# A change to a kernel

A Trainium2 kernel in raw Bass. Each change is traced through the code before it is run; then its result is given, and at the end why.

## The inputs

The reference program's inputs, by name, type and shape:

~~~text
x: float32 [6250, 256]
src: int32 [100000]
dst: int32 [100000]
L0_gnn_W_in: float32 [256, 256]
L0_gnn_b_in: float32 [256]
L0_gnn_W_agg: float32 [3, 256, 256]
L0_gnn_W_self: float32 [3, 256, 256]
L0_gnn_b_hid: float32 [3, 256]
L0_gnn_W_out: float32 [256, 256]
L0_gnn_b_out: float32 [256]
L0_ffn_router_w1: float32 [256, 128]
L0_ffn_router_b1: float32 [128]
L0_ffn_router_w2: float32 [128, 6]
L0_ffn_router_b2: float32 [6]
L0_ffn_expert_w1: float32 [6, 256, 256]
L0_ffn_expert_b1: float32 [6, 256]
L0_ffn_expert_w2: float32 [6, 256, 256]
L0_ffn_expert_b2: float32 [6, 256]
L0_ffn_expert_w3: float32 [6, 256, 256]
L0_ffn_expert_b3: float32 [6, 256]
~~~

## The kernel

This version passes the check below. Parts that the changes do not touch are left out, as marked.

~~~python
from contextlib import ExitStack
import concourse.bass as bass
from concourse import mybir
ACT = mybir.ActivationFunctionType
ALU = mybir.AluOpType
AX = mybir.AxisListType
F32 = mybir.dt.float32
F16 = mybir.dt.float16
I32 = mybir.dt.int32
P = 128
NODES = 6250
EDGES = 100000
C = 256
KC = C // P
LAYERS = 3
EXPERTS = 6
TOP_K = 2
EPS = 1e-5
NT = -(-NODES // P)
BODY = 7
BODIES = NT // BODY
PAIRS = [(0, 2), (2, 4), (4, 6), (6, 7)]
NPAIR = len(PAIRS)
COLS = 784
SLOTS = EDGES // P + NT + 3
RING = 17
STEPS = SLOTS // RING
HALF = 9
HALVES = [(0, HALF), (HALF, RING)]
AW = C + 1
PERM = 8
PW = SLOTS + 1
CUT = 512
SORT_STEPS = 28
PE_COLS = 448
SC_COLS = COLS - PE_COLS
SC_RING = SC_COLS // SORT_STEPS
SC_HALF = SC_RING // 2
# ... lines 39 to 44 stand in the diff
    return b % 2 if b < BODY - 1 else 2
T_BANK = [0, 1, 0, 1]
M_BANK = [2, 3, 4, 2]
G_BANK = [5, 6, 7, 5]
def t_freed(n, q):
    return n * NPAIR + (0 if q < 2 else q - 1)
def gnn_moe(nc, x, tgt, gat, w_in, b_in, w_agg, w_self, b_hid, w_out, b_out,
            r_w1, r_b1, r_w2, r_b2, e_w1, e_b1, e_w2, e_b2, e_w3, e_b3, out):
# ... lines 53 to 58 stand in the diff
        def sb(name, shape, dt=F32):
            return ctx.enter_context(nc.sbuf_tensor(name, shape, dt))
        def sem(name):
            return ctx.enter_context(nc.semaphore(name))
        banks = [ctx.enter_context(nc.psum_tensor(f"bank{k}", [P, CUT], F32)) for k in range(8)]
        acc = sb("acc", [P, NT * AW])
        selfp = sb("selfp", [P, NT * C])
        hT_all = sb("hT_all", [P, NT * C])
        gath = sb("gath", [P, RING * AW])
        onehot = sb("onehot", [P, RING * P])
        misc = sb("misc", [P, BODY * C])
        tables = sb("tables", [P, 2 * SLOTS])
        idx_ring = sb("idx_ring", [P, RING], I32)
        wg = sb("wg", [P, (LAYERS + 1) * KC * C])
        ws = sb("ws", [P, LAYERS * KC * C])
# ... lines 74 to 80 stand in the diff
        eps_t = sb("eps_t", [P, 1])
        rdeg = sb("rdeg", [P, NT])
        mv = sb("mv", [P, NT * 2])
        rstd = sb("rstd", [P, NT])
        nmr = sb("nmr", [P, NT])
        cnt = sb("cnt", [P, NT])
        base = sb("base", [P, NT])
        run_i = sb("run_i", [NT, 1], I32)
# ... lines 89 to 95 stand in the diff
        u_ring = gath[:, 0:BODY * C]
        g_ring = gath[:, BODY * C:2 * BODY * C]
        hT_ring = onehot[:, 0:BODY * C]
        u3 = u_ring.rearrange("p (t c) -> p t c", c=C)
# ... lines 100 to 135 left out
        dec_bi, dec_ci, scattered_recs = (v.bitcast(I32) for v in (dec_b, dec_c, dec_e))
        AFTER = 11 * COLS
        sc_slot, sc_rec, sc_temp, sc_pad = (
            selfp[:, AFTER + r * SC_COLS:AFTER + (r + 1) * SC_COLS].bitcast(I32) for r in range(4))
# ... lines 140 to 162 stand in the diff
        lg3, gt3, rk3, bt3 = (v.rearrange("p (t e) -> p t e", e=EXPERTS)
                              for v in (logits, gates, rank, beat))
        top3 = topv.unsqueeze(2)
        weights_in = sem("weights_in")
# ... lines 167 to 180 left out
        pos_added = sem("pos_added")
# ... lines 182 to 193 left out
        u_ready = sem("u_ready")
        t_done = sem("t_done")
        t_evac = sem("t_evac")
        m_done = sem("m_done")
        m_evac = sem("m_evac")
        g_done = sem("g_done")
        g_evac = sem("g_evac")
        g_stored = sem("g_stored")
        g_free = sem("g_free")
        h_kept = sem("h_kept")
# ... lines 204 to 206 left out
        gathered = [sem(f"gathered{b}") for b in range(RING)]
        ticks = {eng: sem(f"ticks_{name}")
# ... lines 209 to 216 left out
        ffn_weights = sem("ffn_weights")
        x_reloaded = sem("x_reloaded")
        y_loaded = sem("y_loaded")
        xy_used = sem("xy_used")
        x2_ready = sem("x2_ready")
        rh_done = sem("rh_done")
        rh_ready = sem("rh_ready")
        lg_done = sem("lg_done")
# ... lines 225 to 250 stand in the diff
            sp.dma_start(edge_s, gat.rearrange("(p c) -> p c", p=P)).then_inc(edges_in, 16)
            for i in range(BODIES):
                sp.dma_start(acc3[:, i * BODY:(i + 1) * BODY, 0:C],
# ... lines 254 to 262 left out
            sp.dma_start(wg4[:, LAYERS], w_out.rearrange("(k p) c -> p k c", p=P))\
                .then_inc(weights_in, 16)
            with nc.allow_non_contiguous_dma(reason="biases, one per partition"):
                sp.dma_start(bias_in[:, :], b_in.rearrange("(k p) -> p k", p=P))\
# ... lines 267 to 275 stand in the diff
                sp.wait_ge(g_stored, n * 16 + 16)
                sp.sem_inc(g_free, 1)
            sp.wait_ge(acc_zeroed, 1)
            by_slot = rec_dram[0:P * SLOTS, :].rearrange("(p c) a -> p (c a)", p=P)
            sp.dma_start(by_slot, acc[:, 0:SLOTS].bitcast(I32)).then_inc(table_cleared, 16)
# ... lines 281 to 286 left out
            with sp.Fori(0, LAYERS) as l:
                with sp.Fori(0, BODIES) as i:
                    store_g(i, l * BODIES + i + BODIES)
# ... lines 290 to 303 stand in the diff
            with sp.Fori(0, BODIES) as i:
                sp.wait_ge(xy_used, CREDIT + i)
# ... lines 306 to 314 stand in the diff
            pool.iota(iota_f[:, :], [[1, P]], base=0, channel_multiplier=0,
                      allow_small_or_imprecise_dtypes=True).then_inc(consts, 1)
            pool.iota(iota_h, [[1, PW]], base=0, channel_multiplier=0,
                      allow_small_or_imprecise_dtypes=True).then_inc(consts, 1)
            pool.memset(zeros[:, :], 0.0).then_inc(consts, 1)
            pool.memset(eps_t[:, :], EPS).then_inc(consts, 1)
            pool.memset(ones, 1.0).then_inc(consts, 1)
            pool.memset(ident[:, :], 0.0).then_inc(consts, 1)
            pool.wait_ge(consts, 6)
            pool.affine_select(out=ident[:, :], in_=ident[:, :], compare_op=ALU.not_equal, fill=1.0,
                               base=0, pattern=[[-1, P]], channel_multiplier=1).then_inc(consts, 1)
            pool.affine_select(out=lower, in_=ones, compare_op=ALU.is_gt, fill=0.0,
                               base=0, pattern=[[1, P]], channel_multiplier=-1).then_inc(consts, 1)
            pool.affine_select(out=lower_eq, in_=ones[:, 0:NT], compare_op=ALU.is_ge, fill=0.0,
                               base=0, pattern=[[1, NT]], channel_multiplier=-1).then_inc(consts, 1)
            def zero_sums(i, n):
                pool.wait_ge(u_ready, n * BODY + BODY)
                pool.tensor_copy(acc[:, bass.ds(i * (BODY * AW), BODY * AW)],
                                 zeros[:, 0:1].to_broadcast([P, BODY * AW])).then_inc(acc_zeroed, 1)
# ... lines 334 to 351 left out
            with pool.Fori(0, LAYERS) as l:
# ... lines 353 to 355 left out
                with pool.Fori(0, STEPS) as i:
                    n = l * STEPS + i
                    for b in range(RING):
# ... lines 359 to 362 left out
                        go(pool, summed, n * RING + (b + 1))
                        pool.indirect_dma_start(
                            gath3[:, b, 0:C], None, g_dram,
                            bass.IndirectOffsetOnAxis(ap=idx_ring[:, b:b + 1], axis=0))\
# ... lines 367 to 372 stand in the diff
            act.wait_ge(var_ready, 1)
            act.activation(rstd[:, :], mv3[:, :, 1], ACT.Sqrt, bias=eps_t[:, 0:1])\
                .then_inc(std_ready, 1)
            act.wait_ge(weights_in, 16 * (2 + 2 * LAYERS + 2))
            def evac_g(n):
                act.wait_ge(g_free, CREDIT + n)
                for q, (a, z) in enumerate(PAIRS):
                    act.wait_ge(g_done, NPAIR * n + (q + 1))
                    act.copy(g_ring[:, a * C:z * C], banks[G_BANK[q]][:, 0:(z - a) * C])\
                        .then_inc(g_evac, 1)
            def keep_h(i, n, ready):
                go(act, ready, CREDIT + NPAIR * n + NPAIR)
                act.copy(hT_all[:, bass.ds(i * (BODY * C), BODY * C)], hT_ring).then_inc(h_kept, 1)
# ... lines 386 to 388 left out
            with act.Fori(0, BODIES) as i:
                act.wait_ge(t_done, CREDIT + i * NPAIR)
                for b in range(BODY):
                    act.activation(u3[:, b], acc[:, bass.ds(i * (BODY * AW) + b * AW, C)],
                                   ACT.Identity, bias=nmr[:, bass.ds(i * BODY + b, 1)],
                                   scale=rstd[:, bass.ds(i * BODY + b, 1)]).then_inc(u_ready, 1)
# ... lines 395 to 407 left out
            def fill_half(h, step):
                ring = slice(h * SC_HALF, (h + 1) * SC_HALF)
                at = bass.ds(step * SC_RING + h * SC_HALF, SC_HALF)
# ... lines 411 to 420 left out
            with act.Fori(0, LAYERS) as l:
                act.wait_ge(h_kept, CREDIT + l * BODIES + BODIES)
                with act.Fori(0, STEPS) as i:
# ... lines 424 to 428 left out
                    act.copy(hT_self, hT_all[:, bass.ds(i * C, C)]).then_inc(selfT_ready, 1)
# ... lines 430 to 433 left out
                    act.copy(selfp[:, bass.ds(i * C, C)], banks[5][:, 0:C]).then_inc(self_evac, 1)
                with act.Fori(0, BODIES) as i:
                    n = l * BODIES + i + BODIES
                    act.wait_ge(h_kept, CREDIT + n)
                    for q, (a, z) in enumerate(PAIRS):
                        go(act, t_done, CREDIT + n * NPAIR + (q + 1))
                        for k in range(KC):
                            ins = act.activation(hr4[:, a:z, k],
                                                 by_tile(banks[T_BANK[q]], z - a)[:, :, k],
                                                 ACT.Relu, bias=bias_hid[:, bass.ds(l * KC + k, 1)])
                        ins.then_inc(t_evac, 1)
                    keep_h(i, n, t_evac)
                    evac_g(n)
            act.wait_ge(var_ready, 2)
# ... lines 448 to 458 stand in the diff
                for h in range(2):
                    act.wait_ge(rh_done, i * 2 + (h + 1))
                    act.activation(rhT[:, h * FH:(h + 1) * FH], banks[5 + h][:, 0:FH], ACT.Relu,
                                   bias=rb1).then_inc(rh_ready, 1)
# ... lines 463 to 481 stand in the diff
            pe.sem_inc(summed, RING)
            for semaphore in credited:
                pe.sem_inc(semaphore, CREDIT)
# ... lines 485 to 492 left out
            def transposes(n):
                for q, (a, z) in enumerate(PAIRS):
                    pe.wait_ge(u_ready, n * BODY + z)
                    pe.wait_ge(t_evac, CREDIT + t_freed(n, q))
                    for t in range(a, z):
                        for k in range(KC):
                            at = ((t - a) * KC + k) * P
                            ins = pe.transpose(banks[T_BANK[q]][:, at:at + P],
                                               u3[:, t, k * P:(k + 1) * P], ident[:, :])
                    ins.then_inc(t_done, 1)
# ... lines 503 to 517 left out
            with pe.Fori(0, BODIES) as i:
                transposes(i)
                for q, (a, z) in enumerate(PAIRS):
                    pe.wait_ge(t_evac, CREDIT + i * NPAIR + (q + 1))
                    pe.wait_ge(m_evac, CREDIT + i * NPAIR + (1 if q == 3 else 0))
                    for t in range(a, z):
                        for m in range(KC):
                            at = ((t - a) * KC + m) * P
# ... lines 526 to 536 left out
            with pe.Fori(0, PE_COLS // PERM) as i:
                for b in range(PERM):
                    pe.wait_ge(p_ready, i * PERM + (b + 2))
                    for part in range(2):
                        for k, (a, z) in enumerate(SPLIT):
                            ins = pe.matmul(banks[2 * part + k][:, 0:z - a], p_lo[:, b, part],
                                            p_hi[:, b, a:z], start=False, stop=False,
                                            skip_group_check=True)
# ... lines 545 to 578 left out
            pe.wait_ge(ffn_weights, 16 * FFN_LOADS)
            pe.wait_ge(g_evac, CREDIT + NPAIR * BODIES * (LAYERS + 1))
            with pe.Fori(0, BODIES) as i:
                n = i + (LAYERS + 1) * BODIES
                for q, (a, z) in enumerate(PAIRS):
                    pe.wait_ge(u_ready, n * BODY + z)
                    pe.wait_ge(t_evac, CREDIT + t_freed(n, q))
                    for t in range(a, z):
                        for k in range(KC):
                            at = (k * (z - a) + t - a) * P
                            ins = pe.transpose(banks[T_BANK[q]][:, at:at + P],
                                               f_ring[:, t, k * P:(k + 1) * P], ident[:, :])
                    ins.then_inc(t_done, 1)
                pe.wait_ge(t_evac, CREDIT + n * NPAIR + NPAIR)
                pe.wait_ge(rh_ready, CREDIT + i * 2)
# ... lines 594 to 600 stand in the diff
                pe.wait_ge(lg_evac, CREDIT + i)
                for t in range(BODY):
# ... lines 603 to 645 stand in the diff
            def link(ins):
                steps[0] += 1
                ins.then_inc(dve_step, 1)
                dve.wait_ge(dve_step, steps[0])
# ... lines 650 to 760 left out
            with dve.Fori(0, LAYERS) as l:
# ... lines 762 to 764 left out
                with dve.Fori(0, STEPS) as i:
                    n = l * STEPS + i
                    _, nodes = nc.values_load_multi_w_load_instructions(
                        slot_node[:, bass.ds(i * RING, RING)], engines=(mybir.EngineType.DVE,),
                        min_val=0, max_val=NT - 1,
                        skip_runtime_bounds_check_because="the table was cut to this range")
# ... lines 771 to 791 left out
                with dve.Fori(0, BODIES) as i:
                    n = l * BODIES + i + BODIES
                    dve.wait_ge(t_done, CREDIT + n * NPAIR)
                    for b in range(BODY):
                        nc.vector.scalar_tensor_tensor(
# ... lines 797 to 799 left out
                            ALU.mult, ALU.add).then_inc(u_ready, 1)
            dve.wait_ge(ffn_weights, 16 * FFN_LOADS)
            with dve.Fori(0, BODIES) as i:
                here = x2_all[:, bass.ds(i * BODY, BODY), :]
                dve.wait_ge(x_reloaded, i * 16 + 16)
                dve.wait_ge(y_loaded, i * 16 + 16)
                nc.vector.tensor_tensor(here, x_in, y_in, ALU.add).then_inc(xy_used, 1)
                dve.wait_ge(xy_used, CREDIT + i + 1)
# ... lines 808 to 810 left out
            dve.wait_ge(x2_ready, BODIES)
            row_stats(lambda t: x2_all[:, t])
            link(row_scales(2))
# ... lines 814 to 819 stand in the diff
                                            nmr[:, bass.ds(i * BODY + b, 1)],
                                            ALU.mult, ALU.add).then_inc(u_ready, 1)
                dve.wait_ge(lg_done, CREDIT + i + 1)
                nc.vector.tensor_tensor(lg3[:, bass.ds(i * BODY, BODY), :],
# ... lines 824 to 826 left out
                                        ALU.add).then_inc(lg_evac, 1)
            wide = top3.to_broadcast([P, NT, EXPERTS])
            dve.wait_ge(lg_evac, CREDIT + BODIES)
            link(nc.vector.tensor_reduce(topv, lg3, AX.X, ALU.max))
            nc.vector.tensor_tensor(gt3, lg3, wide, ALU.subtract).then_inc(soft_in, 1)
# ... lines 832 to 836 left out
            for o in range(EXPERTS):
# ... lines 838 to 843 left out
                if o < EXPERTS - 1:
                    r = EXPERTS - 1 - o
                    link(nc.vector.tensor_tensor(bt3[:, :, o + 1:],
                                                 gt3[:, :, o:o + 1].to_broadcast([P, NT, r]),
# ... lines 848 to 853 stand in the diff
            dve.wait_ge(soft_exp, 2)
            link(nc.vector.tensor_tensor(gates, gates, rank, ALU.mult))
# ... lines 856 to 882 stand in the diff
           L0_ffn_expert_b2, L0_ffn_expert_w3, L0_ffn_expert_b3):
    import numpy as np
    import concourse.bacc as bacc
# ... lines 886 to 912 left out
~~~

## The check

Each version is built for the chip and then run in the instruction-level simulator with its race detector on. The run must end, and the outputs must be finite and agree with the reference within bounds. A version can fail by a data race, a semaphore race, a deadlock, NaN or inf, wrong values, a read of memory that it has not written, or a refusal by the build. The simulator fills memory that was never written with NaN and refuses most reads of bytes that still belong to an earlier tile.

## Change 1, to the kernel above

~~~diff
--- before.py
+++ after.py
@@ -39,6 +39,15 @@
 assert PE_COLS % PERM == 0 and SC_COLS == SORT_STEPS * 2 * SC_HALF
 assert NT == BODIES * BODY == STEPS and SLOTS == STEPS * RING and COLS % PERM == 0
 FH = BODY * P // 2
+ITEMS = TOP_K * NT
+UNROLL = 8
+EHALF = UNROLL // 2
+ETILES = -(-(ITEMS + EXPERTS - 1) // UNROLL) * UNROLL
+ESTEPS = ETILES // UNROLL
+ROWS = TOP_K * NT * P
+EROW = 7
+WEXP = 3 * KC * C + 2 * KC + C
+WBUFS = 4
 def bank_of(b):
     return b % 4 if b < RING - 1 else 4
 def cum_of(b):
@@ -53,6 +62,10 @@
     g_dram = nc.dram_tensor("g_rows", [NT * P, C], F32, kind="Internal").ap()
     g_tiles = g_dram.rearrange("(t p) c -> p t c", p=P)
     rec_dram = nc.dram_tensor("records", [P * SLOTS + P * COLS, 1], I32, kind="Internal").ap()
+    f_dram = nc.dram_tensor("features", [NT * P, C], F32, kind="Internal").ap()
+    f_tiles = f_dram.rearrange("(t p) c -> p t c", p=P)
+    y_dram = nc.dram_tensor("expert_rows", [ROWS + ETILES * P, C], F32, kind="Internal").ap()
+    y_tiles = y_dram[0:ROWS, :].rearrange("(k t p) c -> p k t c", k=TOP_K, p=P)
     x_tiles = x.rearrange("(t p) c -> p t c", p=P)
     out_tiles = out.rearrange("(t p) c -> p t c", p=P)
     with ExitStack() as ctx:
@@ -74,7 +87,6 @@
         win = sb("win", [P, KC * C])
         bias_in = sb("bias_in", [P, KC])
         bias_hid = sb("bias_hid", [P, LAYERS * KC])
-        bias_e = sb("bias_e", [P, 2 * EXPERTS * KC])
         ident = sb("ident", [P, P])
         iota_f = sb("iota_f", [P, P])
         zeros = sb("zeros", [P, 1])
@@ -89,7 +101,6 @@
         run_j = sb("run_j", [NT, 1], I32)
         run_tiles = sb("run_tiles", [NT, 1])
         run_end = sb("run_end", [NT, 1])
-        w_body = sb("w_body", [P, BODY * EXPERTS])
         acc3 = acc[:, :].rearrange("p (t c) -> p t c", c=AW)
         gath3 = gath[:, :].rearrange("p (t c) -> p t c", c=AW)
         onehot3 = onehot[:, :].rearrange("p (t c) -> p t c", c=P)
@@ -140,23 +151,48 @@
         sc_ring = selfp[:, AFTER + 4 * SC_COLS:AFTER + 4 * SC_COLS + 2 * SC_RING].bitcast(I32)
         slot_ring, rec_ring = sc_ring[:, 0:SC_RING], sc_ring[:, SC_RING:2 * SC_RING]
         x2_all = selfp[:, :].rearrange("p (t c) -> p t c", c=C)
-        fT_all = hT_all[:, :].rearrange("p (k n) -> p k n", k=KC)
-        EW = KC * C
-        ew = acc[:, 0:EXPERTS * 3 * EW].rearrange("p (w e k c) -> p w e k c", w=3, e=EXPERTS, k=KC)
-        EXTRA = EXPERTS * 3 * EW
-        f_ring = acc[:, EXTRA:EXTRA + BODY * C].rearrange("p (t c) -> p t c", c=C)
-        rhT = acc[:, EXTRA + BODY * C:EXTRA + BODY * C + BODY * P]
-        h1T = gath[:, 0:BODY * C].rearrange("p (k n) -> p k n", k=KC)
-        h2T = gath[:, BODY * C:2 * BODY * C].rearrange("p (k n) -> p k n", k=KC)
+        experts = acc[:, 0:EXPERTS * WEXP]
+        ex3 = experts.rearrange("p (e c) -> p e c", e=EXPERTS)
+        f_ring = acc[:, EXPERTS * WEXP:EXPERTS * WEXP + BODY * C].rearrange("p (t c) -> p t c", c=C)
         x_in, y_in = u3, g3
-        be4 = bias_e[:, :].rearrange("p (w e k) -> p w e k", w=2, e=EXPERTS)
+        rhT = gath[:, 0:BODY * P]
+        f_in = [gath[:, b * C:(b + 1) * C] for b in range(UNROLL)]
+        y_out = [gath[:, (UNROLL + b) * C:(UNROLL + b + 1) * C] for b in range(UNROLL)]
+        taken = [0]
+        def room(words, parts=P):
+            a = taken[0]
+            taken[0] += words
+            assert taken[0] <= NT * C
+            return hT_all[0:parts, a:a + words]
+        fT_ring = hT_all[:, 0:BODY * C]
+        wbuf = [room(WEXP) for _ in range(WBUFS)]
+        fT, h1T, h2T = ([room(KC * P) for _ in range(2)] for _ in range(3))
+        item_lo = [room(P) for _ in range(EROW)]
+        item_hi = [room(ETILES) for _ in range(EROW)]
+        chosen, ranked = (room(EXPERTS * ITEMS) for _ in range(2))
+        ch3, ra3 = (v.rearrange("p (e j) -> p e j", e=EXPERTS) for v in (chosen, ranked))
+        item_no, eslot_lo, eslot_hi = (room(ITEMS) for _ in range(3))
+        eslot_i, etemp_i = (room(ITEMS).bitcast(I32) for _ in range(2))
+        gate = [room(NT) for _ in range(TOP_K)]
+        item_i, node_i, pad_i, etest_i = (room(ETILES).bitcast(I32) for _ in range(4))
+        pairs_in = hT_all[:, 0:4 * BODY * C].rearrange("p (b k t c) -> p b k t c", b=2, k=TOP_K, c=C)
         bout_t = onehot[:, 0:C]
         rw1 = onehot[:, C:C + KC * P].rearrange("p (k c) -> p k c", k=KC)
         rw2 = onehot[:, 2 * C:2 * C + EXPERTS]
         rb2 = onehot[:, 2 * C + EXPERTS:2 * C + 2 * EXPERTS]
         rb1 = onehot[:, 2 * C + 2 * EXPERTS:2 * C + 2 * EXPERTS + 1]
-        wT = onehot[0:EXPERTS, 3 * C:3 * C + BODY * P]
-        b3_t = onehot[0:EXPERTS, 3 * C + BODY * P:4 * C + BODY * P]
+        e_lower = onehot[:, 3 * C:3 * C + P]
+        e_ones = onehot[:, 3 * C + P:3 * C + 2 * P]
+        e_at = 3 * C + 2 * P
+        e_lower_eq, ecnt, ebase = (onehot[:, e_at + r * EXPERTS:e_at + (r + 1) * EXPERTS]
+                                   for r in range(3))
+        e_at += 3 * EXPERTS
+        node_ring, item_ring = (onehot[:, e_at + r * UNROLL:e_at + (r + 1) * UNROLL].bitcast(I32)
+                                for r in range(2))
+        e_at += 2 * UNROLL
+        e_past = onehot[0:EXPERTS, e_at:e_at + ETILES]
+        tile_expert = onehot[0:1, e_at + ETILES:e_at + 2 * ETILES].bitcast(I32)
+        e_wide = onehot[0:EXPERTS, e_at + 2 * ETILES:e_at + 2 * ETILES + P]
         NE = NT * EXPERTS
         logits, gates, rank, beat = (misc[:, r * NE:(r + 1) * NE] for r in range(4))
         topv = misc[:, 4 * NE:4 * NE + NT]
@@ -225,26 +261,46 @@
         lg_evac = sem("lg_evac")
         soft_in = sem("soft_in")
         soft_exp = sem("soft_exp")
-        w_ready = sem("w_ready")
-        wT_done = sem("wT_done")
-        wT_ready = sem("wT_ready")
-        h_done = sem("h_done")
-        h_evac = sem("h_evac")
+        f_stored = sem("f_stored")
+        f_free = sem("f_free")
+        e_consts = sem("e_consts")
+        ecnt_ready = sem("ecnt_ready")
+        experts_counted = sem("experts_counted")
+        e_sizes = sem("e_sizes")
+        ebase_sum = sem("ebase_sum")
+        item_ready = sem("item_ready")
+        item_used = sem("item_used")
+        tables_ready = sem("tables_ready")
+        rows_copied = sem("rows_copied")
+        items_copied = sem("items_copied")
+        fx_done = sem("fx_done")
+        fx_ready = sem("fx_ready")
+        words_ready = sem("words_ready")
+        h1_done = sem("h1_done")
+        h1_ready = sem("h1_ready")
+        h2_done = sem("h2_done")
+        h2_ready = sem("h2_ready")
         y_done = sem("y_done")
-        y_added = sem("y_added")
+        y_ready = sem("y_ready")
+        y_scattered = [sem(f"y_scattered{h}") for h in range(2)]
+        y_free = [sem(f"y_free{h}") for h in range(2)]
+        pairs_loaded = [sem(f"pairs_loaded{b}") for b in range(2)]
+        first_added = sem("first_added")
+        body_done = sem("body_done")
         out_stored = sem("out_stored")
         CREDIT = 1
-        credited = (pos_added, xy_used, t_done, t_evac, h_kept, g_free, self_done, lg_done, g_evac,
-                    m_evac, self_evac, rh_ready, lg_evac, h_evac, wT_done)
+        credited = (pos_added, f_free, y_free[0], y_free[1], xy_used, t_done, t_evac, h_kept, g_free, self_done, lg_done, g_evac,
+                    m_evac, self_evac, rh_ready, lg_evac, first_added, body_done)
         N_CONSTS = 9
-        FFN_EARLY = 3
-        FFN_LOADS = FFN_EARLY + 3 * EXPERTS + 5
+        FFN_LOADS = 5 * EXPERTS + 1 + 5
         SPLIT = ((0, CUT), (CUT, SLOTS))
-        WT_PARTS = ((0, 4), (4, BODY))
         block = ctx.enter_context(nc.Block())
         def go(eng, semaphore, value):
             eng.wait_ge(semaphore, value)
             eng.sem_inc(ticks[eng], 1)
+        def after(eng, semaphore, value):
+            if not isinstance(value, int) or value > 0:
+                eng.wait_ge(semaphore, value)
         @block.sync
         def _(sp):
             sp.dma_start(edge_t, tgt.rearrange("(p c) -> p c", p=P)).then_inc(edges_in, 16)
@@ -267,9 +323,6 @@
                     .then_inc(weights_in, 16)
                 sp.dma_start(bias_hid[:, :], b_hid.rearrange("l (k p) -> p (l k)", p=P))\
                     .then_inc(weights_in, 16)
-                for w, b in enumerate((e_b1, e_b2)):
-                    sp.dma_start(bias_e[:, w * EXPERTS * KC:(w + 1) * EXPERTS * KC],
-                                 b.rearrange("e (k p) -> p (e k)", p=P)).then_inc(ffn_weights, 16)
             def store_g(i, n):
                 sp.wait_ge(g_evac, CREDIT + NPAIR * n + NPAIR)
                 sp.dma_start(g_tiles[:, bass.ds(i * BODY, BODY), :], g3).then_inc(g_stored, 16)
@@ -290,14 +343,22 @@
             sp.wait_ge(acc_zeroed, BODIES * (LAYERS + 1))
             for w, src in enumerate((e_w1, e_w2, e_w3)):
                 for e in range(EXPERTS):
-                    sp.dma_start(ew[:, w, e], src[e].rearrange("(k p) c -> p k c", p=P))\
-                        .then_inc(ffn_weights, 16)
+                    sp.dma_start(ex3[:, e, w * KC * C:(w + 1) * KC * C]
+                                 .rearrange("p (k c) -> p k c", k=KC),
+                                 src[e].rearrange("(k p) c -> p k c", p=P)).then_inc(ffn_weights, 16)
+            with nc.allow_non_contiguous_dma(reason="biases, one per partition"):
+                for w, b in enumerate((e_b1, e_b2)):
+                    at = 3 * KC * C + w * KC
+                    for e in range(EXPERTS):
+                        sp.dma_start(ex3[:, e, at:at + KC], b[e].rearrange("(k p) -> p k", p=P))\
+                            .then_inc(ffn_weights, 16)
+            sp.dma_start(ex3[:, :, WEXP - C:WEXP], e_b3.unsqueeze(0).to_broadcast([P, EXPERTS, C]))\
+                .then_inc(ffn_weights, 16)
             sp.wait_ge(g_stored, 16 * BODIES * (LAYERS + 1))
             sp.wait_ge(h_kept, CREDIT + BODIES * (LAYERS + 1))
             sp.dma_start(rw1, r_w1.rearrange("(k p) c -> p k c", p=P)).then_inc(ffn_weights, 16)
             with nc.allow_non_contiguous_dma(reason="a bias, one per partition"):
                 sp.dma_start(rb1, r_b1.rearrange("(p a) -> p a", a=1)).then_inc(ffn_weights, 16)
-            sp.dma_start(b3_t, e_b3).then_inc(ffn_weights, 16)
             sp.dma_start(rw2, r_w2).then_inc(ffn_weights, 16)
             sp.dma_start(rb2, r_b2.unsqueeze(0).to_broadcast([P, EXPERTS])).then_inc(ffn_weights, 16)
             sp.dma_start(bout_t, b_out.unsqueeze(0).to_broadcast([P, C])).then_inc(ffn_weights, 16)
@@ -306,9 +367,30 @@
                 sp.dma_start(x_in, x_tiles[:, bass.ds(i * BODY, BODY), :]).then_inc(x_reloaded, 16)
                 sp.dma_start(y_in, g_tiles[:, bass.ds(i * BODY, BODY), :]).then_inc(y_loaded, 16)
             with sp.Fori(0, BODIES) as i:
-                sp.wait_ge(y_added, (i + 1) * (NPAIR * (EXPERTS + 1)) + NPAIR)
-                sp.dma_start(out_tiles[:, bass.ds(i * BODY, BODY), :],
-                             x2_all[:, bass.ds(i * BODY, BODY), :]).then_inc(out_stored, 16)
+                sp.wait_ge(u_ready, (i + (LAYERS + 1) * BODIES) * BODY + BODY)
+                sp.dma_start(f_tiles[:, bass.ds(i * BODY, BODY), :], f_ring).then_inc(f_stored, 16)
+                sp.wait_ge(f_stored, i * 16 + 16)
+                sp.sem_inc(f_free, 1)
+            with sp.Fori(0, ESTEPS) as i:
+                for h in range(2):
+                    sp.wait_ge(y_scattered[h], i * (16 * EHALF) + 16 * EHALF)
+                    sp.sem_inc(y_free[h], 1)
+            def load_pairs(i, b):
+                for k in range(TOP_K):
+                    sp.dma_start(pairs_in[:, b, k], y_tiles[:, k, i * BODY:(i + 1) * BODY, :])\
+                        .then_inc(pairs_loaded[b], 16)
+            sp.wait_ge(y_ready, ETILES)
+            for i in range(BODIES):
+                if i >= 2:
+                    sp.wait_ge(body_done, CREDIT + i - 1)
+                load_pairs(i, i % 2)
+                if i >= 1:
+                    sp.wait_ge(body_done, CREDIT + i)
+                    sp.dma_start(out_tiles[:, (i - 1) * BODY:i * BODY, :],
+                                 x2_all[:, (i - 1) * BODY:i * BODY, :]).then_inc(out_stored, 16)
+            sp.wait_ge(body_done, CREDIT + BODIES)
+            sp.dma_start(out_tiles[:, (BODIES - 1) * BODY:, :], x2_all[:, (BODIES - 1) * BODY:, :])\
+                .then_inc(out_stored, 16)
             sp.wait_ge(out_stored, 16 * BODIES)
         @block.gpsimd
         def _(pool):
@@ -367,6 +449,63 @@
                             .then_inc(gathered[b], 16)
                 with pool.Fori(0, BODIES) as i:
                     zero_sums(i, l * BODIES + i + BODIES)
+            pool.wait_ge(g_evac, CREDIT + NPAIR * BODIES * (LAYERS + 1))
+            pool.wait_ge(h_kept, CREDIT + BODIES * (LAYERS + 1))
+            pool.memset(e_ones, 1.0).then_inc(e_consts, 1)
+            pool.iota(item_no, [[P, ITEMS]], base=1, channel_multiplier=1,
+                      allow_small_or_imprecise_dtypes=True).then_inc(e_consts, 1)
+            pool.iota(pad_i, [[P, ETILES]], base=ROWS, channel_multiplier=1).then_inc(e_consts, 1)
+            pool.wait_ge(e_consts, 3)
+            pool.affine_select(out=e_lower, in_=e_ones, compare_op=ALU.is_gt, fill=0.0,
+                               base=0, pattern=[[1, P]], channel_multiplier=-1).then_inc(e_consts, 1)
+            pool.affine_select(out=e_lower_eq, in_=e_ones[:, 0:EXPERTS], compare_op=ALU.is_ge,
+                               fill=0.0, base=0, pattern=[[1, EXPERTS]],
+                               channel_multiplier=-1).then_inc(e_consts, 1)
+            def gather_tile(b):
+                pool.indirect_dma_start(
+                    f_in[b], None, f_dram,
+                    bass.IndirectOffsetOnAxis(ap=node_ring[:, b:b + 1], axis=0))\
+                    .then_inc(gathered[b], 16)
+            def copy_rows(i):
+                for b in range(UNROLL):
+                    go(pool, gathered[b], (i + LAYERS * STEPS) * 16)
+                pool.tensor_copy(node_ring, node_i[:, bass.ds(i * UNROLL, UNROLL)])\
+                    .then_inc(rows_copied, 1)
+                go(pool, rows_copied, i + 1)
+            def copy_items(i):
+                if not isinstance(i, int):
+                    for h in range(2):
+                        go(pool, y_scattered[h], i * (16 * EHALF))
+                pool.tensor_copy(item_ring, item_i[:, bass.ds(i * UNROLL, UNROLL)])\
+                    .then_inc(items_copied, 1)
+                go(pool, items_copied, i + 1)
+            def scatter_tile(i, b):
+                go(pool, y_ready, i * UNROLL + (b + 1))
+                pool.indirect_dma_start(
+                    y_dram, bass.IndirectOffsetOnAxis(ap=item_ring[:, b:b + 1], axis=0),
+                    y_out[b], None).then_inc(y_scattered[b // EHALF], 16)
+            def expert_step(i):
+                copy_rows(i + 1)
+                copy_items(i)
+                for b in range(UNROLL):
+                    go(pool, fx_done, i * UNROLL + (b + 1))
+                    gather_tile(b)
+                    scatter_tile(i, b)
+            pool.wait_ge(f_stored, 16 * BODIES)
+            pool.wait_ge(tables_ready, 1)
+            copy_rows(0)
+            for b in range(UNROLL):
+                gather_tile(b)
+            expert_step(0)
+            with pool.Fori(0, ESTEPS - 2) as i:
+                expert_step(i + 1)
+            pool.wait_ge(items_copied, ESTEPS - 1)
+            for h in range(2):
+                pool.wait_ge(y_scattered[h], (ESTEPS - 1) * (16 * EHALF))
+            pool.tensor_copy(item_ring, item_i[:, ETILES - UNROLL:]).then_inc(items_copied, 1)
+            pool.wait_ge(items_copied, ESTEPS)
+            for b in range(UNROLL):
+                scatter_tile(ESTEPS - 1, b)
         @block.scalar
         def _(act):
             act.wait_ge(consts, N_CONSTS)
@@ -448,11 +587,13 @@
             act.activation(rstd[:, :], mv3[:, :, 1], ACT.Sqrt, bias=eps_t[:, 0:1])\
                 .then_inc(std_ready, 1)
             act.wait_ge(ffn_weights, 16 * FFN_LOADS)
+            fT3 = fT_ring.rearrange("p (k n) -> p k n", k=KC)
             with act.Fori(0, BODIES) as i:
                 n = i + (LAYERS + 1) * BODIES
+                act.wait_ge(rh_ready, CREDIT + i * 2)
                 for q, (a, z) in enumerate(PAIRS):
                     act.wait_ge(t_done, CREDIT + n * NPAIR + (q + 1))
-                    act.copy(fT_all[:, :, bass.ds(i * (BODY * P) + a * P, (z - a) * P)],
+                    act.copy(fT3[:, :, a * P:z * P],
                              banks[T_BANK[q]][:, 0:(z - a) * C].rearrange("p (k n) -> p k n", k=KC))\
                         .then_inc(t_evac, 1)
                 act.wait_ge(lg_done, CREDIT + i)
@@ -463,19 +604,33 @@
             for k in range(2):
                 act.wait_ge(soft_in, k + 1)
                 act.activation(gates, gates, ACT.Exp).then_inc(soft_exp, 1)
-            with act.Fori(0, BODIES) as i:
-                for h, (a, z) in enumerate(WT_PARTS):
-                    act.wait_ge(wT_done, CREDIT + i * 2 + (h + 1))
-                    act.copy(wT[:, a * P:z * P], banks[h][0:EXPERTS, 0:(z - a) * P])\
-                        .then_inc(wT_ready, 1)
-                for e in range(EXPERTS):
-                    for w, dst in enumerate((h1T, h2T)):
-                        for k in range(4):
-                            h, m = k // 2, k % 2
-                            act.wait_ge(h_done, i * (EXPERTS * 8) + (8 * e + 4 * w + k + 1))
-                            act.activation(dst[:, m, h * FH:(h + 1) * FH], banks[k][:, 0:FH],
-                                           ACT.Relu, bias=be4[:, w, e, m:m + 1])\
-                                .then_inc(h_evac, 1)
+            def features_out(n, b):
+                after(act, fx_done, n + 1)
+                after(act, h1_done, n - 1)
+                act.copy(fT[b % 2], banks[b % 2][:, 0:C]).then_inc(fx_ready, 1)
+            def hidden_out(n, b, w, dst, done, ready, used):
+                after(act, done, n + 1)
+                after(act, used, n - 1)
+                for m in range(KC):
+                    at = 3 * KC * C + w * KC + m
+                    ins = act.activation(dst[b % 2][:, m * P:(m + 1) * P],
+                                         banks[2 + 2 * w + b % 2][:, m * P:(m + 1) * P], ACT.Relu,
+                                         bias=wbuf[b % WBUFS][:, at:at + 1])
+                ins.then_inc(ready, 1)
+            def act_slot(n, b, first=0, last=WBUFS):
+                if first <= 0 < last:
+                    features_out(n, b)
+                if first <= 1 < last:
+                    hidden_out(n - 1, b - 1, 0, h1T, h1_done, h1_ready, h2_done)
+                if first <= 2 < last:
+                    hidden_out(n - 2, b - 2, 1, h2T, h2_done, h2_ready, y_done)
+            for b in range(UNROLL):
+                act_slot(b, b, last=b + 1)
+            with act.Fori(0, ESTEPS - 1) as i:
+                for b in range(UNROLL):
+                    act_slot((i + 1) * UNROLL + b, b)
+            for b in range(2):
+                act_slot(ETILES + b, b, first=b + 1)
         @block.tensor
         def _(pe):
             pe.wait_ge(consts, N_CONSTS)
@@ -594,7 +749,7 @@
                 for h in range(2):
                     for k in range(KC):
                         ins = pe.matmul(banks[5 + h][:, 0:FH], rw1[:, k],
-                                        fT_all[:, k, bass.ds(i * (BODY * P) + h * FH, FH)],
+                                        fT_ring[:, k * 2 * FH + h * FH:k * 2 * FH + (h + 1) * FH],
                                         start=(k == 0), stop=(k == KC - 1))
                     ins.then_inc(rh_done, 1)
                 pe.wait_ge(rh_ready, CREDIT + i * 2 + 2)
@@ -603,43 +758,73 @@
                     ins = pe.matmul(banks[7][:, t * EXPERTS:(t + 1) * EXPERTS],
                                     rhT[:, t * P:(t + 1) * P], rw2, start=True, stop=True)
                 ins.then_inc(lg_done, 1)
-            pe.sem_inc(y_added, NPAIR)
-            with pe.Fori(0, BODIES) as i:
-                pe.wait_ge(w_ready, i + 1)
-                pe.wait_ge(h_evac, CREDIT + i * (EXPERTS * 8))
-                for h, (a, z) in enumerate(WT_PARTS):
-                    for t in range(a, z):
-                        ins = pe.transpose(banks[h][0:EXPERTS, (t - a) * P:(t - a + 1) * P],
-                                           w_body[:, t * EXPERTS:(t + 1) * EXPERTS], ident[:, :])
-                    ins.then_inc(wT_done, 1)
-                pe.wait_ge(wT_ready, i * 2 + 2)
-                for q, (a, z) in enumerate(PAIRS):
-                    pe.wait_ge(y_added, i * (NPAIR * (EXPERTS + 1)) + (q + 1))
-                    for t in range(a, z):
-                        ins = pe.matmul(banks[4 + q][:, (t - a) * C:(t - a + 1) * C],
-                                        wT[:, t * P:(t + 1) * P], b3_t, start=True, stop=True)
-                    ins.then_inc(y_done, 1)
-                for e in range(EXPERTS):
-                    for w in range(2):
-                        for k in range(4):
-                            h, m = k // 2, k % 2
-                            pe.wait_ge(h_evac, CREDIT + i * (EXPERTS * 8) + (8 * e + (2 * h + 2) * w))
-                            for kk in range(KC):
-                                rhs = (fT_all[:, kk, bass.ds(i * (BODY * P) + h * FH, FH)]
-                                       if w == 0 else h1T[:, kk, h * FH:(h + 1) * FH])
-                                ins = pe.matmul(banks[k][:, 0:FH],
-                                                ew[:, w, e, kk, m * P:(m + 1) * P], rhs,
-                                                start=(kk == 0), stop=(kk == KC - 1))
-                            ins.then_inc(h_done, 1)
-                    for q, (a, z) in enumerate(PAIRS):
-                        pe.wait_ge(h_evac, CREDIT + i * (EXPERTS * 8) + (8 * e + (6 if z * P <= FH else 8)))
-                        pe.wait_ge(y_added, i * (NPAIR * (EXPERTS + 1)) + ((e + 1) * NPAIR + q + 1))
-                        for t in range(a, z):
-                            for kk in range(KC):
-                                ins = pe.matmul(banks[4 + q][:, (t - a) * C:(t - a + 1) * C],
-                                                h2T[:, kk, t * P:(t + 1) * P], ew[:, 2, e, kk],
-                                                start=(kk == 0), stop=(kk == KC - 1))
-                        ins.then_inc(y_done, 1)
+            pe.wait_ge(e_consts, 5)
+            pe.wait_ge(ecnt_ready, 1)
+            pe.matmul(banks[0][0:EXPERTS, 0:1], ecnt, e_ones[:, 0:1], start=True, stop=True)\
+                .then_inc(experts_counted, 1)
+            pe.wait_ge(e_sizes, 1)
+            pe.matmul(banks[1][:, 0:EXPERTS], e_wide, e_lower[0:EXPERTS, 0:EXPERTS],
+                      start=True, stop=False)
+            pe.matmul(banks[1][:, 0:EXPERTS], e_lower, ecnt, start=False, stop=True)
+            pe.matmul(banks[2][0:EXPERTS, 0:1], e_lower_eq[0:EXPERTS, 0:EXPERTS],
+                      run_tiles[0:EXPERTS, :], start=True, stop=True).then_inc(ebase_sum, 1)
+            pe.matmul(banks[3][:, 0:ETILES], ident[:, :], zeros[:, :].to_broadcast([P, ETILES]),
+                      start=True, stop=False, skip_group_check=True)
+            pe.sem_inc(item_used, EROW)
+            with pe.Fori(0, ITEMS // EROW) as i:
+                for b in range(EROW):
+                    pe.wait_ge(item_ready, i * EROW + (b + 1))
+                    pe.matmul(banks[3][:, 0:ETILES], item_lo[b], item_hi[b], start=False, stop=False,
+                              skip_group_check=True).then_inc(item_used, 1)
+            pe.matmul(banks[3][:, 0:ETILES], ident[:, :], zeros[:, :].to_broadcast([P, ETILES]),
+                      start=False, stop=True, skip_group_check=True)
+            pe.matmul(banks[4][:, 0:ETILES], e_ones[0:EXPERTS, :], e_past, start=True, stop=True)\
+                .then_inc(item_used, 1)
+            def turn(n, b, step):
+                pe.wait_ge(gathered[b], (step + LAYERS * STEPS + 1) * 16)
+                after(pe, fx_ready, n - 1)
+                for k in range(KC):
+                    ins = pe.transpose(banks[b % 2][:, k * P:(k + 1) * P],
+                                       f_in[b][:, k * P:(k + 1) * P], ident[:, :])
+                ins.then_inc(fx_done, 1)
+            def hidden(n, b, w, src, src_ready, done, bank_read):
+                after(pe, src_ready, n + 1)
+                if w == 0:
+                    after(pe, words_ready, n + 1)
+                after(pe, bank_read, n - 1)
+                for m in range(KC):
+                    for k in range(KC):
+                        at = w * KC * C + k * C + m * P
+                        ins = pe.matmul(banks[2 + 2 * w + b % 2][:, m * P:(m + 1) * P],
+                                        wbuf[b % WBUFS][:, at:at + P],
+                                        src[b % 2][:, k * P:(k + 1) * P],
+                                        start=(k == 0), stop=(k == KC - 1))
+                ins.then_inc(done, 1)
+            def rows_out(n, b):
+                after(pe, h2_ready, n + 1)
+                after(pe, y_ready, n - 1)
+                for k in range(KC):
+                    at = 2 * KC * C + k * C
+                    ins = pe.matmul(banks[6 + b % 2][:, 0:C], h2T[b % 2][:, k * P:(k + 1) * P],
+                                    wbuf[b % WBUFS][:, at:at + C], start=(k == 0), stop=(k == KC - 1))
+                ins.then_inc(y_done, 1)
+            def pe_slot(n, b, step, first=0, last=WBUFS):
+                if first <= 0 < last:
+                    turn(n, b, step)
+                if first <= 1 < last:
+                    hidden(n - 1, b - 1, 0, fT, fx_ready, h1_done, h1_ready)
+                if first <= 2 < last:
+                    hidden(n - 2, b - 2, 1, h1T, h1_ready, h2_done, h2_ready)
+                if first <= 3 < last:
+                    rows_out(n - 3, b - 3)
+            pe.wait_ge(tables_ready, 1)
+            for b in range(UNROLL):
+                pe_slot(b, b, 0, last=b + 1)
+            with pe.Fori(0, ESTEPS - 1) as i:
+                for b in range(UNROLL):
+                    pe_slot((i + 1) * UNROLL + b, b, i + 1)
+            for b in range(3):
+                pe_slot(ETILES + b, b, 0, first=b + 1)
         @block.vector
         def _(dve):
             steps = [0]
@@ -814,6 +999,7 @@
             with dve.Fori(0, BODIES) as i:
                 n = i + (LAYERS + 1) * BODIES
                 dve.wait_ge(t_done, CREDIT + n * NPAIR)
+                go(dve, f_free, CREDIT + i)
                 for b in range(BODY):
                     nc.vector.tensor_scalar(f_ring[:, b], selfp[:, bass.ds(i * (BODY * C) + b * C, C)],
                                             rstd[:, bass.ds(i * BODY + b, 1)],
@@ -848,6 +1034,11 @@
                                                  gt3[:, :, o + 1:], ALU.is_ge))
                     link(nc.vector.tensor_tensor(rk3[:, :, o + 1:], rk3[:, :, o + 1:],
                                                  bt3[:, :, o + 1:], ALU.add))
+            by_expert = rk3.rearrange("p t e -> p e t")
+            for k in range(TOP_K):
+                link(nc.vector.tensor_scalar(ch3[:, :, k * NT:(k + 1) * NT], by_expert, float(k), None,
+                                             ALU.is_equal))
+            nc.vector.tensor_reduce(ecnt, ch3, AX.X, ALU.add).then_inc(ecnt_ready, 1)
             link(nc.vector.tensor_scalar(rank, rank, float(TOP_K), None, ALU.is_lt))
             link(nc.vector.tensor_reduce(topv, gt3, AX.X, ALU.max))
             nc.vector.tensor_tensor(gt3, gt3, wide, ALU.subtract).then_inc(soft_in, 1)
@@ -856,27 +1047,94 @@
             link(nc.vector.tensor_reduce(topv, gt3, AX.X, ALU.add))
             link(nc.vector.reciprocal(topv, topv))
             link(nc.vector.tensor_tensor(gt3, gt3, wide, ALU.mult))
-            with dve.Fori(0, BODIES) as i:
-                dve.wait_ge(wT_done, CREDIT + i * 2)
-                nc.vector.tensor_copy(w_body[:, :], gates[:, bass.ds(i * (BODY * EXPERTS),
-                                                                     BODY * EXPERTS)])\
-                    .then_inc(w_ready, 1)
-                for e in range(EXPERTS + 1):
-                    for q, (a, z) in enumerate(PAIRS):
-                        done = i * (NPAIR * (EXPERTS + 1)) + (e * NPAIR + q + 1)
-                        dve.wait_ge(y_done, done)
-                        dve.wait_ge(y_added, done)
-                        for t in range(a, z):
-                            here = selfp[:, bass.ds(i * (BODY * C) + t * C, C)]
-                            part = banks[4 + q][:, (t - a) * C:(t - a + 1) * C]
-                            if e == 0:
-                                ins = nc.vector.tensor_tensor(here, here, part, ALU.add)
-                            else:
-                                gate = gates[:, bass.ds(i * (BODY * EXPERTS)
-                                                        + (t * EXPERTS + e - 1), 1)]
-                                ins = nc.vector.scalar_tensor_tensor(here, part, gate, here,
-                                                                     ALU.mult, ALU.add)
-                        ins.then_inc(y_added, 1)
+            for k in range(TOP_K):
+                picked = ch3[:, :, k * NT:(k + 1) * NT].rearrange("p e t -> p t e")
+                link(nc.vector.tensor_tensor(bt3, gt3, picked, ALU.mult))
+                link(nc.vector.tensor_reduce(gate[k], bt3, AX.X, ALU.add))
+            dve.wait_ge(experts_counted, 1)
+            link(nc.vector.tensor_scalar(run_i[0:EXPERTS, :], banks[0][0:EXPERTS, 0:1], float(P - 1),
+                                         None, ALU.add))
+            link(nc.vector.tensor_scalar(run_j[0:EXPERTS, :], run_i[0:EXPERTS, :], 7, None,
+                                         ALU.arith_shift_right))
+            link(nc.vector.tensor_copy(run_tiles[0:EXPERTS, :], run_j[0:EXPERTS, :]))
+            nc.vector.tensor_scalar(e_wide, e_ones[0:EXPERTS, :], run_tiles[0:EXPERTS, 0:1], float(P),
+                                    ALU.mult, ALU.mult).then_inc(e_sizes, 1)
+            dve.wait_ge(ebase_sum, 1)
+            link(nc.vector.tensor_copy(ebase, banks[1][:, 0:EXPERTS]))
+            link(nc.vector.tensor_copy(run_end[0:EXPERTS, :], banks[2][0:EXPERTS, 0:1]))
+            for e in range(EXPERTS):
+                ins = nc.vector.tensor_tensor_scan(ra3[:, e], ch3[:, e], ch3[:, e], ebase[:, e:e + 1],
+                                                   ALU.add, ALU.bypass)
+            link(ins)
+            link(nc.vector.tensor_tensor(ranked, ranked, chosen, ALU.mult))
+            link(nc.vector.tensor_reduce(eslot_lo, ra3.rearrange("p e j -> p j e"), AX.X, ALU.add))
+            link(nc.vector.tensor_scalar(eslot_i, eslot_lo, -1.0, None, ALU.add))
+            link(nc.vector.tensor_scalar(etemp_i, eslot_i, 7, None, ALU.arith_shift_right))
+            link(nc.vector.tensor_copy(eslot_hi, etemp_i))
+            link(nc.vector.tensor_scalar(etemp_i, eslot_i, P - 1, None, ALU.bitwise_and))
+            link(nc.vector.tensor_copy(eslot_lo, etemp_i))
+            link(nc.vector.tensor_scalar(e_past, iota_f[0:EXPERTS, 0:ETILES],
+                                         run_end[0:EXPERTS, 0:1], None, ALU.is_ge))
+            with dve.Fori(0, ITEMS // EROW) as i:
+                for b in range(EROW):
+                    dve.wait_ge(item_used, i * EROW + (b + 1))
+                    at = bass.ds(i * EROW + b, 1)
+                    nc.vector.tensor_scalar(item_lo[b], iota_f[:, :], eslot_lo[:, at],
+                                            item_no[:, at], ALU.is_equal, ALU.mult)
+                    nc.vector.tensor_scalar(item_hi[b], iota_f[:, 0:ETILES], eslot_hi[:, at], None,
+                                            ALU.is_equal).then_inc(item_ready, 1)
+            dve.wait_ge(item_used, ITEMS + EROW + 1)
+            link(nc.vector.tensor_scalar(item_i, banks[3][:, 0:ETILES], -1.0, None, ALU.add))
+            link(nc.vector.tensor_scalar(etest_i, item_i, float(NT * P), float(-NT * P),
+                                         ALU.is_ge, ALU.mult))
+            link(nc.vector.tensor_tensor(node_i, item_i, etest_i, ALU.add))
+            link(nc.vector.tensor_scalar(node_i, node_i, 0.0, None, ALU.max))
+            link(nc.vector.tensor_scalar(etest_i, item_i, 0.0, None, ALU.is_lt))
+            link(nc.vector.tensor_scalar(pad_i, pad_i, 1.0, None, ALU.add))
+            link(nc.vector.tensor_tensor(pad_i, pad_i, etest_i, ALU.mult))
+            link(nc.vector.tensor_tensor(item_i, item_i, pad_i, ALU.add))
+            link(nc.vector.tensor_scalar(tile_expert, banks[4][0:1, 0:ETILES], float(EXPERTS - 1),
+                                         None, ALU.min))
+            dve.sem_inc(tables_ready, 1)
+            def words_in(n, b, expert):
+                after(dve, y_done, n - 3)
+                after(dve, y_ready, n - 3)
+                nc.vector.tensor_copy(wbuf[b % WBUFS], experts[:, bass.ds(expert * WEXP, WEXP)])\
+                    .then_inc(words_ready, 1)
+            def rows_in(n, b, step):
+                after(dve, y_done, n + 1)
+                dve.wait_ge(y_free[b // EHALF], CREDIT + step)
+                nc.vector.tensor_tensor(y_out[b], banks[6 + b % 2][:, 0:C],
+                                        wbuf[b % WBUFS][:, WEXP - C:WEXP], ALU.add)\
+                    .then_inc(y_ready, 1)
+            def load_experts(step):
+                _, which = nc.values_load_multi_w_load_instructions(
+                    tile_expert[:, bass.ds(step * UNROLL, UNROLL)],
+                    engines=(mybir.EngineType.DVE,), min_val=0, max_val=EXPERTS - 1,
+                    skip_runtime_bounds_check_because="the table was cut to this range")
+                return which
+            which = load_experts(0)
+            for b in range(UNROLL):
+                words_in(b, b, which[b])
+                if b >= 3:
+                    rows_in(b - 3, b - 3, 0)
+            with dve.Fori(0, ESTEPS - 1) as i:
+                which = load_experts(i + 1)
+                for b in range(UNROLL):
+                    words_in((i + 1) * UNROLL + b, b, which[b])
+                    rows_in((i + 1) * UNROLL + b - 3, (b - 3) % UNROLL, i + 1 if b >= 3 else i)
+            for b in range(3):
+                rows_in(ETILES + b - 3, UNROLL + b - 3, ESTEPS - 1)
+            for i in range(BODIES):
+                dve.wait_ge(pairs_loaded[i % 2], 16 * TOP_K * (i // 2 + 1))
+                for k in range(TOP_K):
+                    for t in range(i * BODY, (i + 1) * BODY):
+                        ins = nc.vector.scalar_tensor_tensor(
+                            x2_all[:, t], pairs_in[:, i % 2, k, t - i * BODY], gate[k][:, t:t + 1],
+                            x2_all[:, t], ALU.mult, ALU.add)
+                    ins.then_inc(first_added if k == 0 else body_done, 1)
+                    if k == 0:
+                        dve.wait_ge(first_added, CREDIT + i + 1)
 def kernel(x, src, dst, L0_gnn_W_in, L0_gnn_b_in, L0_gnn_W_agg, L0_gnn_W_self, L0_gnn_b_hid,
            L0_gnn_W_out, L0_gnn_b_out, L0_ffn_router_w1, L0_ffn_router_b1, L0_ffn_router_w2,
            L0_ffn_router_b2, L0_ffn_expert_w1, L0_ffn_expert_b1, L0_ffn_expert_w2,
~~~

### Trace

1. The diff, in order.
   - Constants: ITEMS=98, UNROLL=8, ETILES=104, ESTEPS=13, ROWS=12544, WEXP=1796, WBUFS=4.
   - DRAM: `f_dram` and `y_dram` (ROWS+13312 rows). `bias_e` and `w_body` are removed.
   - Views: `experts` and `f_ring` in acc. `rhT`, `f_in`, `y_out` in gath. `fT_ring`, `room(...)` pieces and `pairs_in` in hT_all. `e_*` tables in onehot.
   - Semaphores: a new set, new credits, FFN_LOADS=36, and helper `after`.
   - SP: expert loads, feature stores, `y_free`, pair loads and output stores.
   - Pool: constants, gathers, scatters.
   - ACT: `fT3` evacuation and the expert evacuations.
   - PE: counting matmuls on banks 0-4, then a pipeline on banks 0-7.
   - DVE: sorting items by expert, weight copies, bias adds, final weighted sum.

2. Do the views fit?
   - acc holds 49*257=12593 words. The experts take 6*1796=10776, plus 1792 is 12568.
   - hT_all holds 12544. Running total: wbuf 7184, fT/h1T/h2T 8720, item_lo 9616, item_hi 10344, chosen/ranked 11520, three item rows 11814, two ints 12010, gates 12108, four tables 12524.
   - gath needs 4096 of 4369. onehot ends at 1266+128=1394 of 2176. All fit, and total SBUF shrinks.

3. Expert loads: 18 weights, 12 biases and one b3 make 31. Then rw1, rb1, rw2, rb2, bout make 36, equal to FFN_LOADS. Inside a record, biases sit at 1536..1539 and b3 at 1540..1795. The reads `3 * KC * C + w * KC + m` and `WEXP - C:WEXP` agree.

4. Can `fT_ring`, now one body wide, be overwritten while PE reads it? ACT's evacuation for body i is preceded by `act.wait_ge(rh_ready, CREDIT + i * 2)`. Each earlier rh_ready follows a rh_done, hence the router matmuls of body i-1. PE reads at k*896+h*448, which matches `fT3`. `rhT` in gath overlaps `x_in`. The DVE read of `x_in` precedes x2, the normalised features, the transposes and then rh_done. Closed.

5. `f_ring` has a second reader, the SP store. SP waits u_ready (i+28)*7+7; the earlier total is 49+147=196=28*7. DVE waits f_free 1+i, given after store i-1 has landed. For i=0 the credit suffices, and i=6 needs 7, which six stores and the credit give. `go(dve, ...)` depends on a `ticks` entry for DVE in lines left out.

6. Pool constants overwrite onehot and hT_all. They wait for all g_evac and h_kept, so hT_ring has no reader left. The affine_selects wait e_consts 3, PE waits 5, and DVE first touches `e_ones` after experts_counted, which follows that PE wait.

7. Sort arithmetic.
   - `ch3` marks rank==k before `rank` is replaced by is_lt. Item j=k*49+t has one expert.
   - Bank 0 gets counts, and (count+127)>>7 gives tiles. Bank 1 gets 128*earlier tiles plus earlier partitions' counts. The inclusive scan minus 1 gives a 0-based slot.
   - At most 103 tiles are used, below 104.
   - Bank 3 receives item number+1, and empty slots yield -1. Node is item minus 6272 where needed, clipped at 0. A pad item is -1+(pad+1), a unique row from 12544 to 25855.
   - `e_past` summed over 6 partitions gives the tile's expert, clipped to 5.
   - Every row 0..12543 is one item, so all the rows read later are scattered.

8. item_used: seeded 7. DVE trip 0 waits 1..7, trip 1 starts at 8 (first matmul). The last trip, i=13, waits 98. The tail waits 98+7+1=106, reached by the bank 4 matmul, which follows the closing bank 3 matmul. The Trainium skill's TensorE page says matmuls complete in program order, so both banks are final. The accumulation has one start, over bank 3 alone, and no other group uses that bank in the meantime.

9. Banks before the pipeline: 0 and 1 were evacuated by ACT, with t_evac awaited. PE waits tables_ready before its first transpose, so DVE's reads of banks 0-4 are over. Every table write is linked before `dve.sem_inc(tables_ready, 1)`, so this sequencer increment does not run ahead of an engine write. Banks 5 and 6 follow rh_ready, and bank 7 follows lg_evac, which DVE awaits before making tables. The matmuls write only PSUM, and Pool never touches PSUM.

10. Pipeline at tile n.
   - turn(n) waits fx_ready n-1, so tile n-2 left bank b%2.
   - hidden(n-1) waits fx_ready n and words_ready n. Negative b gives -1%4=3 and -1%2=1, matching tile 7.
   - ACT features_out(n) waits h1_done n-1; hidden_out waits its consumer at n-1 of its own tile number.
   - words_in(n) waits y_done and y_ready at n-3, so tile n-4 left wbuf. ACT's bias reads precede h2_ready, hence y_done.
   - Epilogue: PE does hidden(103), hidden(102), rows(101); then hidden(103), rows(102); then rows(103). ACT and DVE epilogues also reach 104.

11. Does this cycle deadlock? Scatter(i,7) needs rows of tile 8i+7, in PE slot 8i+10, whose turn needs gathered[2] of step i+1. That gather was issued at b=2 of the same Pool step. Scatter(i,0) needs slot 8i+3, gathered one step before. rows_in(0) in DVE needs words of tiles 0..2, written by then. rows_in of step s needs y_free 1+s; those scatters need only y_ready up to 8s. No cycle.

12. Counters: gathered before experts is 147*16, and turn(step 0) waits 148*16. copy_rows(i+1) waits step i's gathers, so node_ring is not rewritten under a DMA. copy_items(1) waits 64 in both halves. Can a later scatter fill that count? Step 1's scatters come after copy_items(1), so no. The last copy waits items_copied 12 and y_scattered 768, and SP's last wait is 832.

13. Do parallel scatters collide in `y_dram`? All indices are distinct, within a DMA and between them; whether the detector uses actual rows is not shown. SP loads pairs only after 832 in both halves, so all y rows have landed.

14. Final sum: pairs_in overlaps wbuf, free after y_ready 104. Body 0 waits 32 on buffer 0. Body 2's load waits body_done 2 (credit plus body 0), so it cannot meet body 0's wait. k=1 reads x2 after first_added i+2. Outputs for body i-1 wait body_done 1+i. All seven stores are awaited.

15. Operand legality: no Pool operand is in PSUM, each DVE op takes at most one PSUM tensor, SBUF pairs start at partition 0, and register loads cover [1,8] of `tile_expert` after its link.

16. Nothing found fails. The riskiest new access is the weight copy into `wbuf[b % WBUFS]`, closed by `after(dve, y_done, n - 3)` together with `after(dve, y_ready, n - 3)`. Residual doubt lies in the omitted `ticks` lines and in how scatters to one DRAM tensor are judged. The forecast is a pass.

Verdict before the run: it passes the check (chance of passing: 82 in 100).

### Result

The version passed the check.

## Why change 1 passed

A near version failed with a semaphore race:

~~~text
SemaphoreRace: DVE (I-4358) waits for semaphore $205 pairs_loaded >= 32, which can be met by SP (I-240) (incremented it to 16), SP (I-241) (incremented it to 32) and also by SP (I-242) (incremented it to 48), SP (I-243) (incremented it to 64): on hardware the wait may pass after either.
~~~

From that version to this one:

~~~diff
--- before.py
+++ after.py
@@ -285,5 +285,5 @@
         y_scattered = [sem(f"y_scattered{h}") for h in range(2)]
         y_free = [sem(f"y_free{h}") for h in range(2)]
-        pairs_loaded = sem("pairs_loaded")
+        pairs_loaded = [sem(f"pairs_loaded{b}") for b in range(2)]
         first_added = sem("first_added")
         body_done = sem("body_done")
@@ -379,5 +379,5 @@
                 for k in range(TOP_K):
                     sp.dma_start(pairs_in[:, b, k], y_tiles[:, k, i * BODY:(i + 1) * BODY, :])\
-                        .then_inc(pairs_loaded, 16)
+                        .then_inc(pairs_loaded[b], 16)
             sp.wait_ge(y_ready, ETILES)
             for i in range(BODIES):
@@ -1127,5 +1127,5 @@
                 rows_in(ETILES + b - 3, UNROLL + b - 3, ESTEPS - 1)
             for i in range(BODIES):
-                dve.wait_ge(pairs_loaded, 16 * TOP_K * (i + 1))
+                dve.wait_ge(pairs_loaded[i % 2], 16 * TOP_K * (i // 2 + 1))
                 for k in range(TOP_K):
                     for t in range(i * BODY, (i + 1) * BODY):
~~~

The easiest place to break is the final pair loading. SP issues `load_pairs(0, 0)` and, because the `if i >= 2` wait is skipped, `load_pairs(1, 1)` with no wait for body 0. Four DMAs are then in flight, each adding 16.

In the near version all four incremented one `pairs_loaded`, and DVE's first wait was 32. The message says SP I-240 and I-241 can meet it, and so can I-242 and I-243, which raise it to 48 and 64. Body 1's completions could therefore let DVE read body 0's rows too early.

The deciding rule is in the message, and the Trainium skill's DMA page agrees that DMAs in flight that share a semaphore can fill each other's count: a wait that counts only some of them can be met by the others, unless their increments are ordered after that wait or after the increments that the wait counts.

Here `.then_inc(pairs_loaded[b], 16)` splits the count by buffer, and DVE waits `pairs_loaded[i % 2]` for `16 * TOP_K * (i // 2 + 1)`: 32, 64, 96, 128 for bodies 0, 2, 4, 6 and 32, 64, 96 for bodies 1, 3, 5. Body 2's load shares semaphore 0 with body 0, but `sp.wait_ge(body_done, CREDIT + i - 1)` holds it until body_done is 2, after body 0 was consumed. Both increments of one body may land in either order, since the wait needs both. A chip run was not run.

The trace in hindsight. The forecast was right. Step 14 decided the spot the near version broke: body 0 waits 32 on its own buffer's semaphore, and body 2's load waits body_done 2. It did not say that body 1's load is issued unheld beside body 0's, which is why body 0's wait for 32 needs a semaphore that body 1's load does not increment, and step 16 named the `wbuf` copy as the riskiest access instead. Step 5 rested on left-out `ticks` lines. Step 13 left open how the detector treats the scatters to `y_dram`; the result settles both for the simulator only.

To carry over. When a change double-buffers DMA loads, list the loads that can be in flight before the first consumer wait, and check that, where that wait counts only some of them, no load that it does not count increments its semaphore, unless that load's increment is ordered after that wait or after the increments that the wait counts.
